# A change to a kernel

A Trainium2 kernel in raw Bass. Each change is traced through the code before it is run; then its result is given, and at the end why.

## The kernel

This version passes the check below. Parts that the changes do not touch are left out, as marked.

~~~python
from contextlib import ExitStack
import numpy as _np
import concourse.bass as bass
from concourse import mybir
F32 = mybir.dt.float32
BF16 = mybir.dt.bfloat16
ALU = mybir.AluOpType
ACT = mybir.ActivationFunctionType
AX = mybir.AxisListType
B, C, H, W = 4, 128, 64, 64
N = H * W
T = N // 128
BANK = 512
NB = N // BANK
ds = bass.ds
def columns(widths):
    at, out = 0, {}
    for name, width in widths:
        out[name] = slice(at, at + width)
        at += width
    return out, at
# ... lines 22 to 25 left out
def sparse_attention_layer(nc, x, w, weights_in, first_in, rest_in):
    CH = 1024
# ... lines 28 to 35 left out
    with ctx:
        sb = lambda name, shape, dt=F32: ctx.enter_context(nc.sbuf_tensor("l0_" + name, shape, dt))
        sem = lambda name: ctx.enter_context(nc.semaphore("l0_" + name))
# ... lines 39 to 64 left out
        ps = ctx.enter_context(nc.psum_tensor("l0_ps", [128, 8, BANK], F32))
# ... lines 66 to 82 left out
        def _(pool):
            with pool.Fori(0, B) as b:
                with pool.Fori(0, T // 2) as i:
                    for h in range(2):
                        pool.wait_ge(q_out, b * NB + NB)
                        pool.wait_ge(logits_mm, (b * T + i * 2 + h) * NC + NC)
                        nc.gpsimd.tensor_copy(qm[:, h, :], q[:, ds(i * 256 + h * 128, 128)]).then_inc(qm_ready, 1)
        @block.tensor
        def _(pe):
            pe.sem_inc(logits_mm, 2 * NC)
            pe.sem_inc(av_mm, AV_CREDIT)
            pe.wait_ge(weights_in, 16)
            pe.wait_ge(first_in, 16)
            with pe.Fori(0, B) as b:
                pe.wait_ge(banks_free, b + 1)
                for j in range(NB):
                    nc.tensor.matmul(ps[:, j, :], wt("q_w"), x[:, ds(b * N + j * BANK, BANK)], start=True,
# ... lines 100 to 123 left out
                for t in range(T):
                    ins = nc.tensor.matmul(ps[:, t // 4, (t % 4) * 128:(t % 4 + 1) * 128],
                                           rinv[:, t:t + 1].broadcast_to([128, 128]), ident, start=True, stop=True)
# ... lines 127 to 134 left out
                def step(new, old, h):
# ... lines 136 to 145 left out
                    def transpose(g):
# ... lines 147 to 149 left out
                        for j in range(4):
                            at = (4 * g + j) * 128
                            ins = nc.tensor.transpose(ps[:, 4 + g % 2, j * 128:(j + 1) * 128],
                                                      E[:, 1 - h, at:at + 128], ident)
# ... lines 154 to 164 left out
                    for work, a in PE_ORDER:
                        if work == "logit" and new is not None:
                            logit(a // 2, a % 2)
                        if work == "transpose" and old is not None:
                            transpose(a)
                        if work == "product" and old is not None:
                            product(a)
                step(0, None, 0)
                with pe.Fori(0, T // 2 - 1) as i:
# ... lines 174 to 178 left out
                for j in range(NB):
                    for tap in range(9):
                        dy, dx = tap // 3, tap % 3
                        at = L0_AT["lin_w"].start + tap * C
                        ins = nc.tensor.matmul(ps[:, j, :], w[:, at:at + C], y[:, 8 * j + dy:8 * j + dy + 8, dx:dx + W],
# ... lines 184 to 187 left out
        def _(act):
            act.sem_inc(even_out, 1)
            act.sem_inc(o_out, 2)
            act.wait_ge(weights_in, 16)
            act.wait_ge(border_zero, 1)
            with act.Fori(0, B) as b:
# ... lines 194 to 205 left out
                def step(new, old, h):
# ... lines 207 to 216 left out
                    def copy(g):
                        act.wait_ge([even_mm, odd_mm][g % 2], (b * T + old) * (G // 2) + g // 2 + 1)
                        act.wait_ge(av_mm, (b * T + old) * G + g - 1 + AV_CREDIT)
                        nc.scalar.activation(attnT[:, g % 2, :], ps[:, 4 + g % 2, :],
                                             ACT.Copy).then_inc([even_out, odd_out][g % 2], 1)
                    if new is not None:
                        if old is not None:
                            act.drain()
                        nc.scalar.activation(offsets[:, h, :], params[:, ds(new, 1), :].rearrange("p a b -> p (a b)"),
                                             ACT.Copy)
                        act.drain()
                    for work, a in [(relus, 0), (copy, 0), (relus, 1), (exps, 0), (exps, 1), (copy, 2), (relus, 2),
                                    (exps, 2), (copy, 4), (relus, 3), (copy, 5), (exps, 3), (copy, 7)]:
                        if (old if work == copy else new) is not None:
                            work(a)
                    if old is not None:
                        act.wait_ge(av_mm, (b * T + old) * G + G + AV_CREDIT)
                        nc.scalar.activation(y[:, ds(old * 2 + 1, 2), 1:W + 1],
                                             ps[:, 7 - h, 0:128].rearrange("p (a c) -> p a c", a=2),
                                             ACT.Copy).then_inc(o_out, 1)
                step(0, None, 0)
                with act.Fori(0, T // 2 - 1) as i:
# ... lines 239 to 248 left out
        def _(dve):
            dve.sem_inc(s_ready, 2)
            dve.sem_inc(mask_done, 2)
            dve.sem_inc(odd_out, 1)
            dve.sem_inc(residual_done, 2)
            dve.sem_inc(banks_free, 1)
# ... lines 255 to 257 left out
            with dve.Fori(0, B) as b:
                nc.vector.tensor_copy(xb, x[:, ds(b * N, N)]).then_inc(x_copied, 1)
                dve.wait_ge(q_out, b * NB + NB)
                nc.vector.tensor_tensor(qsq, q[:], q[:], ALU.mult).then_inc(q_squared, 1)
                for j in range(NB):
                    dve.wait_ge(v_mm, b * NB + j + 1)
                    nc.vector.tensor_tensor(vT[:, j * BANK:(j + 1) * BANK].rearrange("p (a c) -> p a c", a=4),
                                            ps[:, j, :].rearrange("p (a c) -> p a c", a=4),
                                            wt("v_b").unsqueeze(1).broadcast_to([128, 4, 128]),
# ... lines 267 to 294 left out
                nc.vector.tensor_tensor(wb[:].rearrange("p (t a) -> p t a", a=2), wb[:].rearrange("p (t a) -> p t a", a=2),
                                        wt("branch_b2").unsqueeze(1).broadcast_to([128, T, 2]), ALU.add)
# ... lines 297 to 307 left out
                def step(new, old, h):
# ... lines 309 to 324 left out
                    for work, a in [(exponents, 0), (copy, 1), (exponents, 1), (mask, 0), (mask, 1), (copy, 3),
                                    (exponents, 2), (mask, 2), (exponents, 3), (copy, 6), (mask, 3)]:
                        if (old if work == copy else new) is not None:
                            work(a)
                    if new is not None:
# ... lines 330 to 338 left out
                with dve.Fori(0, T // 2 - 1) as i:
# ... lines 340 to 343 left out
                for j in range(NB):
# ... lines 345 to 348 left out
                    part = x[:, ds(b * N + j * BANK, BANK)]
                    nc.vector.tensor_tensor(part, part, lin[:, j % 2, :], ALU.add).then_inc(residual_done, 1)
                dve.wait_ge(rest_in, 16)
                dve.sem_inc(banks_free, 1)
# ... lines 353 to 357 left out
PARTS = 3
SEL = 32
def scan_layer(nc, x, w, sel, weights_in, conv_weights):
    CH = 1024
    NC = N // CH
    CB = CH // BANK
# ... lines 364 to 366 left out
    with ctx:
        sb = lambda name, shape, dt=F32: ctx.enter_context(nc.sbuf_tensor("l1_" + name, shape, dt))
        sem = lambda name: ctx.enter_context(nc.semaphore("l1_" + name))
# ... lines 370 to 372 left out
        stack = sb("stack", [PARTS * SEL, 4, N], BF16)
        delta = sb("delta", [128, N])
        du = sb("du", [128, N])
        g = sb("g", [128, N])
        ring = sb("ring", [128, 10 * CH])
        slots = lambda at, n: ring[:, at * CH:(at + n) * CH].rearrange("p (s n) -> p s n", s=n)
        decay, h, hc, c_row = slots(0, 2), slots(2, 4), slots(6, 2), slots(8, 2)
# ... lines 380 to 383 left out
        dt_raw = du[0:R1, :]
        QT = N // 4
        soft = [du[:, i * QT:(i + 1) * QT] for i in range(3)]
        conv_raw = delta[:, 0:10 * C]
        carry = sb("carry", [128, S1])
# ... lines 389 to 393 left out
        ps = ctx.enter_context(nc.psum_tensor("l1_ps", [128, 8, BANK], F32))
        flat = lambda a, n: ps[:, a:a + n, :].rearrange("p a b -> p (a b)")
        b_row = [flat(0, CB), flat(2, CB)]
        c_psum = flat(4, CB)
        y_sum = flat(6, CB)
# ... lines 399 to 408 left out
        b_mm = sem("b_mm"); c_mm = sem("c_mm"); c_ready = sem("c_ready"); decay_ready = sem("decay_ready")
        inp_done = sem("inp_done"); scan_done = sem("scan_done"); hc_done = sem("hc_done"); sum_mm = sem("sum_mm")
# ... lines 411 to 413 left out
        def _(sp):
            sp.dma_start(conv_raw, conv_weights).then_inc(conv_in, 16)
            with sp.Fori(0, B) as b:
                for hf in range(2):
                    sp.wait_ge(parts_ready, b * 2 + hf + 1)
                    for grp in range(4):
                        for a in range(PARTS):
                            sp.dma_start(stack[a * SEL:(a + 1) * SEL, grp, hf * HALF:(hf + 1) * HALF],
                                         parts[grp * SEL:(grp + 1) * SEL, a, :]).then_inc(stack_in, 16)
        @block.tensor
        def _(pe):
            pe.sem_inc(sum_mm, 2)
            pe.wait_ge(weights_in, 32)
            pe.wait_ge(setup, 1)
            with pe.Fori(0, B) as b:
                pe.wait_ge(banks_free, b + 1)
                for j in range(NB):
                    nc.tensor.matmul(ps[:, j, :], wt("in_w"), x[:, ds(b * N + j * BANK, BANK)], start=True,
# ... lines 432 to 439 left out
                for t in range(T):
                    ins = nc.tensor.matmul(ps[:, t // 4, (t % 4) * 128:(t % 4 + 1) * 128],
                                           rstd[:, t:t + 1].broadcast_to([128, 128]), ident, start=True, stop=True)
# ... lines 443 to 455 left out
                def convolution(j):
                    pe.wait_ge(delta_out, b * NB + j + 1)
                    xs = x[:, ds(b * N, N)].rearrange("p (r c) -> p r c", c=W)
                    out = ps[:, j, :].rearrange("p (r c) -> p r c", c=W)
                    order = [(0, 0)] + [(dy, dx) for dy in (-1, 0, 1) for dx in (-1, 0, 1) if (dy, dx) != (0, 0)]
                    for n, (dy, dx) in enumerate(order):
# ... lines 462 to 479 left out
                def broadcast_B(c, m, grp, i, s):
                    pe.wait_ge(inp_done, unit + c * S1 + m + 1)
                    for k in range(CB):
                        ins = nc.tensor.matmul(b_row[s][:, k * BANK:(k + 1) * BANK], sel[:, ds(i * 128, 128)],
                                               stack[:, grp, c * CH + k * BANK:c * CH + (k + 1) * BANK], start=True,
                                               stop=True)
                    ins.then_inc(b_mm, 1)
                def broadcast_C(c, m, grp, i):
                    pe.wait_ge(c_ready, unit + c * S1 + m + 1)
                    for k in range(CB):
                        ins = nc.tensor.matmul(c_psum[:, k * BANK:(k + 1) * BANK], sel[:, ds(i * 128, 128)],
                                               stack[:, 2 + grp, c * CH + k * BANK:c * CH + (k + 1) * BANK], start=True,
                                               stop=True)
                    ins.then_inc(c_mm, 1)
                def add_state(c, m, s, start=False, stop=False):
                    pe.wait_ge(hc_done, unit + c * S1 + m + 5)
                    for k in range(CB):
                        ins = nc.tensor.matmul(y_sum[:, k * BANK:(k + 1) * BANK], ident,
                                               hc[:, s, k * BANK:(k + 1) * BANK], start=start, stop=stop)
# ... lines 499 to 503 left out
                for c in range(NC):
                    for m in range(LAG + 2):
# ... lines 506 to 510 left out
                        elif c:
# ... lines 512 to 514 left out
                        elif c:
                            last_of_group(c - 1, S1 - 1)
                    with pe.Fori(LAG + 2, SEL - 1, 2) as i:
# ... lines 518 to 528 left out
                    with pe.Fori(2, SEL - 1, 2) as i:
# ... lines 530 to 544 left out
        def _(act):
            act.sem_inc(c_ready, 1)
# ... lines 547 to 549 left out
            with act.Fori(0, B) as b:
# ... lines 551 to 591 left out
                for c in range(NC):
                    with act.Fori(0, S1 - 1, 2) as n:
                        for s in range(2):
                            count = (b * NC + c) * S1 + n + s
                            act.wait_ge(scan_done, count + 1)
                            nc.scalar.activation(decay[:, s, :], delta[:, c * CH:(c + 1) * CH], ACT.Exp,
                                                 scale=wt("A")[:, ds(n + s, 1)]).then_inc(decay_ready, 1)
                            act.wait_ge(c_mm, count + 1)
                            act.wait_ge(hc_done, count + 3)
                            nc.scalar.activation(c_row[:, s, :], c_psum, ACT.Copy).then_inc(c_ready, 1)
        @block.gpsimd
        def _(pool):
            pool.sem_inc(hc_done, 4)
            with pool.Fori(0, B * NC * S1 - 3, 4) as n:
                for s in range(4):
                    pool.wait_ge(c_ready, n + s + 2)
                    pool.wait_ge(scan_done, n + s + 3)
                    pool.wait_ge(sum_mm, n + s + 1)
                    nc.gpsimd.tensor_tensor(hc[:, s % 2, :], h[:, s, :], c_row[:, s % 2, :], ALU.mult).then_inc(hc_done, 1)
        @block.vector
        def _(dve):
            dve.sem_inc(banks_free, 1)
            dve.sem_inc(bc_free, 1)
            dve.sem_inc(soft_free, 1)
            dve.sem_inc(inp_done, 2)
            dve.sem_inc(scan_done, 2)
            dve.sem_inc(y_out, 1)
            dve.sem_inc(stack_in, 16)
# ... lines 620 to 628 left out
            nc.vector.tensor_tensor(taps[:], conv_raw[:, C:].rearrange("p (t c) -> p t c", c=C),
                                    conv_raw[:, 0:C].unsqueeze(1).broadcast_to([128, 9, C]), ALU.mult).then_inc(taps_ready, 1)
            with dve.Fori(0, B) as b:
# ... lines 632 to 652 left out
                def split(hf):
# ... lines 654 to 661 left out
                    dve.sem_inc(parts_ready, 1)
                    dve.sem_inc(bc_free, 1)
                nc.vector.memset(carry[:], 0.0)
# ... lines 665 to 677 left out
                nc.vector.tensor_tensor(du[:], delta[:], u, ALU.mult)
# ... lines 679 to 688 left out
                dve.sem_inc(prep_done, 1)
                unit = b * NC * S1
                def state_input(c, m, s):
                    dve.wait_ge(b_mm, unit + c * S1 + m + 1)
                    dve.wait_ge(hc_done, unit + c * S1 + m + 1)
                    dve.wait_ge(inp_done, unit + c * S1 + m + 2)
                    nc.vector.tensor_tensor(h[:, s, :], du[:, c * CH:(c + 1) * CH], b_row[s % 2], ALU.mult)\
                        .then_inc(inp_done, 1)
                def scan(c, m, s):
                    dve.wait_ge(inp_done, unit + c * S1 + m + 3)
                    dve.wait_ge(decay_ready, unit + c * S1 + m + 1)
                    nc.vector.tensor_tensor_scan(h[:, s, :], decay[:, s % 2, :], h[:, s, :], carry[:, ds(m, 1)],
                                                 ALU.mult, ALU.add).then_inc(scan_done, 1)
                def keep(c, m, s):
                    dve.wait_ge(scan_done, unit + c * S1 + m + 3)
                    nc.vector.tensor_scalar(carry[:, ds(m, 1)], h[:, s, CH - 1:CH], 1.0, None, ALU.mult)
                def add_y(c):
                    dve.wait_ge(sum_mm, unit + c * S1 + S1 + 2)
                    part = g[:, c * CH:(c + 1) * CH]
                    nc.vector.tensor_tensor(part, part, y_sum, ALU.add).then_inc(y_out, 1)
                for c in range(NC):
                    for m in range(4):
                        state_input(c, m, m)
                        for lag, run in ((1, scan), (2, keep)):
                            if m >= lag:
                                run(c, m - lag, m - lag)
                            elif c:
# ... lines 716 to 718 left out
                    with dve.Fori(4, S1 - 3, 4) as m:
                        for s in range(4):
                            state_input(c, m + s, s)
                            scan(c, m + s - 1, (s - 1) % 4)
                            keep(c, m + s - 2, (s - 2) % 4)
                scan(NC - 1, S1 - 1, 3)
                add_y(NC - 1)
                for j in range(NB):
                    dve.wait_ge(out_mm, b * NB + j + 1)
                    part = x[:, ds(b * N + j * BANK, BANK)]
                    nc.vector.tensor_tensor(part, part, ps[:, j, :], ALU.add)
                dve.drain()
                dve.sem_inc(banks_free, 1)
L2_WEIGHTS = [("h_w", C), ("f_w", 1), ("g_w", 1), ("h_b", C), ("f_b", 1), ("g_b", 1)]
L2_AT, L2_WIDTH = columns(L2_WEIGHTS)
def rank_one_attention_layer(nc, x, w, weights_in, loads):
    BANK_ORDER = [*range(1, NB), 0]
    ctx = ExitStack()
    with ctx:
        sb = lambda name, shape, dt=F32: ctx.enter_context(nc.sbuf_tensor("l2_" + name, shape, dt))
        sem = lambda name: ctx.enter_context(nc.semaphore("l2_" + name))
# ... lines 740 to 754 left out
        ps = ctx.enter_context(nc.psum_tensor("l2_ps", [128, 8, BANK], F32))
# ... lines 756 to 761 left out
        def _(sp):
            for to, at, signal in loads:
                sp.dma_start(to, at).then_inc(signal, 16)
        @block.tensor
        def _(pe):
            pe.sem_inc(tile_mm, 2)
            pe.wait_ge(weights_in, 16)
            with pe.Fori(0, B) as b:
                for j in BANK_ORDER:
# ... lines 771 to 778 left out
                    nc.tensor.matmul(ps[:, j, :], wt("g_w").broadcast_to([128, 128]),
                                     x[:, ds(b * N + j * BANK, BANK)], start=True, stop=True).then_inc(g_mm, 1)
# ... lines 781 to 798 left out
                with pe.Fori(1, T - 2, 2) as t:
# ... lines 800 to 803 left out
                pe.sem_inc(tile_mm, 1)
        @block.scalar
        def _(act):
            act.wait_ge(weights_in, 16)
            with act.Fori(0, B) as b:
# ... lines 809 to 813 left out
                with act.Fori(0, T - 1, 2) as t:
                    for s in range(2):
                        act.wait_ge(tile_mm, b * T + t + s + 1)
                        nc.scalar.activation(E[:, s, :], g[:], ACT.Exp, scale=f[:, ds(t + s, 1)],
                                             bias=neg_max[:, ds(t + s, 1)],
                                             accum_out=zsum[:, s:s + 1]).then_inc(exp_ready, 1)
        @block.vector
        def _(dve):
            dve.sem_inc(bank_free, NB)
            dve.wait_ge(weights_in, 16)
            with dve.Fori(0, B) as b:
                nc.vector.tensor_copy(xb[:], x[:, ds(b * N, N)]).then_inc(xb_ready, 1)
# ... lines 826 to 843 left out
                for n, j in enumerate(BANK_ORDER):
                    dve.wait_ge(h_mm, b * NB + n + 1)
                    nc.vector.tensor_tensor(hT[:, j * BANK:(j + 1) * BANK].rearrange("p (a c) -> p a c", a=4),
                                            ps[:, j, :].rearrange("p (a c) -> p a c", a=4),
                                            wt("h_b").unsqueeze(1).broadcast_to([128, 4, C]), ALU.add).then_inc(h_out, 1)
                with dve.Fori(0, T - 1, 2) as t:
                    for s in range(2):
# ... lines 851 to 853 left out
                        nc.vector.tensor_scalar(hs[:, s, :], hT[:, ds((t + s) * C, C)], zinv[:, s:s + 1], None,
                                                ALU.mult).then_inc(hs_ready, 1)
                for j in range(NB):
                    dve.wait_ge(sum_mm, b * NB + j + 1)
                    part = x[:, ds(b * N + j * BANK, BANK)]
# ... lines 859 to 861 left out
TI = DI // 128
S3 = 16
# ... lines 864 to 868 left out
L3_WEIGHTS = [("u_w", DI), ("z_w", DI), ("bc_w", TI * (DT_AT + R3)), ("dtr_w", DI), ("out_w", DI), ("ident", C),
              ("A", TI * S3), ("conv_b", TI), ("dtr_b", TI), ("D", TI), ("gn_w", 1), ("gn_b", 1),
              ("group_mean", C), ("below_top", 2)]
L3_AT, L3_WIDTH = columns(L3_WEIGHTS)
def two_way_scan_layer(nc, xp, w, conv_rows, sel, weights_in, out):
    L = B * N
    CH = BANK
    NCH = L // CH
    UNITS = S3 * TI
# ... lines 878 to 888 stand in the diff
        col = lambda name, i, n=1: w[:, L3_AT[name].start + i:L3_AT[name].start + i + n]
        taps = sb("taps", [128, K3, DI])
        ring = sb("ring", [128, 24 * CH])
        slots = lambda at, n: ring[:, at * CH:(at + n) * CH].rearrange("p (s n) -> p s n", s=n)
        decay, h, hc, c_row = slots(0, DS), slots(DS, 8), slots(16, 4), slots(20, 4)
        u = sb("u", [128, 2, TI, CH])
        gate = sb("gate", [128, 2, TI, CH])
        delta = sb("delta", [128, 2, TI, CH])
        du = sb("du", [128, 2, TI, CH])
        stack = sb("stack", [PARTS * SEL, 2, CH], BF16)
        z1, z2, z3 = (sb(f"z{i}", [128, TI, CH]) for i in (1, 2, 3))
        gated = sb("gated", [128, TI, CH])
# ... lines 901 to 912 stand in the diff
        bc_mm = sem("bc_mm"); dt_out = sem("dt_out"); high = sem("high"); rest_ready = sem("rest_ready")
# ... lines 914 to 920 stand in the diff
        def chunks(engine, body):
            for d in range(2):
                first = d * NCH
                body(first, 0, d, 0, d - 1 if d else None, (d, 1), (d, 2))
                with engine.Fori(0, NCH // 2 - 2) as i:
                    body(i * 2 + (first + 1), 1, d, i * 2 + 1, d, (d, i * 2 + 2), (d, i * 2 + 3))
                    body(i * 2 + (first + 2), 0, d, i * 2 + 2, d, (d, i * 2 + 3), (d, i * 2 + 4))
                turn = (lambda n: (1, n)) if d == 0 else (lambda n: None)
                body(first + NCH - 3, 1, d, NCH - 3, d, (d, NCH - 2), (d, NCH - 1))
                body(first + NCH - 2, 0, d, NCH - 2, d, (d, NCH - 1), turn(0))
                body(first + NCH - 1, 1, d, NCH - 1, d, turn(0), turn(1))
# ... lines 932 to 946 stand in the diff
                def prep_u(K, d, c, e, some=range(K3)):
                    at = (c - (NCH - 1)) * -CH if d else c * CH
                    if 0 in some:
                        pe.wait_ge(delta_out, K * TI + e + 1)
                    for k in some:
                        shift = PAD - k if d else k - PAD
                        ins = nc.tensor.matmul([even, odd][e], taps[:, k, e * 128:(e + 1) * 128],
                                               xp[:, ds(at + (PAD + shift), CH)], start=k == 0, stop=k == K3 - 1)
                    if K3 - 1 in some:
                        ins.then_inc(u_mm, 1)
                def prep_z(K, d, c):
                    at = (c - (NCH - 1)) * -CH if d else c * CH
                    for e in range(TI):
                        pe.wait_ge(u_out, K * TI + e + 1)
                        nc.tensor.matmul([even, odd][e], col("z_w", e * 128, 128), xp[:, ds(at + PAD, CH)], start=True,
                                         stop=True).then_inc(z_mm, 1)
                def prep_bc(K, p):
                    pe.wait_ge(gate_out, K * TI + TI)
                    for e in range(TI):
                        ins = nc.tensor.matmul(odd[0:DT_AT + R3, :], col("bc_w", e * (DT_AT + R3), DT_AT + R3),
                                               u[:, p, e, :], start=e == 0, stop=e == TI - 1)
                    ins.then_inc(bc_mm, 1)
                def prep_delta(K):
                    pe.wait_ge(dt_out, K + 1)
                    for e in range(TI):
                        if e == 0:
                            if not isinstance(K, int) or K:
                                pe.wait_ge(recon_ready, K)
                        else:
                            pe.wait_ge(rest_ready, K + 1)
                        nc.tensor.matmul([even, odd][e],
                                         w[DT_AT:DT_AT + R3, L3_AT["dtr_w"].start + e * 128:L3_AT["dtr_w"].start + (e + 1) * 128],
                                         dt_raw, start=True, stop=True).then_inc(delta_mm, 1)
                def broadcasts(K, n, p):
                    if n == 0:
                        pe.wait_ge(stack_ready, K + 1)
# ... lines 983 to 991 stand in the diff
                    for e in range(TI):
                        pe.wait_ge(hc_done, K * UNITS + (n * TI + e + 9))
                        nc.tensor.matmul(y_sum[:, e, :], ident, hc[:, (n * TI + e) % 4, :], start=n == 0,
                                         stop=n == S3 - 1).then_inc(sum_mm, 1)
                def project(K):
                    pe.wait_ge(gated_ready, K + 2)
                    for e in range(TI):
# ... lines 999 to 1001 left out
                def body(K, p, d, c, prev_d, after, later):
                    for n in range(S3):
                        broadcasts(K, n, p)
                        if n >= LAG:
                            add_state(K, n - LAG)
                        elif prev_d is not None:
                            add_state(K - 1, S3 + n - LAG)
                        if after is not None:
                            if n < K3:
                                prep_u(K + 1, *after, 1, [n])
                            if n == 4:
                                prep_z(K + 1, *after)
                            if n == N_BC:
                                prep_bc(K + 1, 1 - p)
                            if n == N_DELTA:
                                prep_delta(K + 1)
                        if n >= S3 - K3 and later is not None:
                            prep_u(K + 2, *later, 0, [n - (S3 - K3)])
                        if n == 5 and prev_d is not None:
                            if after is not None:
                                pe.wait_ge(gate_out, (K + 1) * TI + 1)
                            project(K - 1)
                pe.sem_inc(sum_mm, 4)
# ... lines 1025 to 1032 left out
                chunks(pe, body)
                for n in range(S3 - LAG, S3):
                    add_state(2 * NCH - 1, n)
                project(2 * NCH - 1)
            @block.scalar
            def _(act):
                def silus(K, p):
                    for e in range(TI):
                        act.wait_ge(u_mm, K * TI + e + 1)
                        if not isinstance(K, int) or K:
                            act.wait_ge(gated_ready, K)
                        nc.scalar.activation(u[:, p, e, :], [even, odd][e], ACT.Silu,
                                             bias=col("conv_b", e)).then_inc(u_out, 1)
# ... lines 1046 to 1053 stand in the diff
                    act.wait_ge(rest_ready, K + 1)
                    nc.scalar.activation(part[:], rest[:], ACT.Copy).then_inc(middle, 1)
                def deltas(K, p):
                    for e in range(TI):
                        act.wait_ge(delta_mm, K * TI + e + 1)
                        nc.scalar.activation(delta[:, p, e, :], [even, odd][e], ACT.Identity,
                                             bias=col("dtr_b", e)).then_inc(delta_out, 1)
                    act.drain()
                    nc.scalar.activation(z1[:], delta[:, p, :, :], ACT.Abs)
                    act.drain()
                    nc.scalar.activation(z1[:], z1[:], ACT.Exp, scale=-1.0).then_inc(exp_ready, 1)
# ... lines 1065 to 1107 stand in the diff
                for n in range(AHEAD):
                    decays(0, n, 0)
                chunks(act, body)
            @block.gpsimd
            def _(pool):
                def input_rate(K, p):
# ... lines 1114 to 1132 stand in the diff
                input_rate(0, 0)
                chunks(pool, body)
            @block.vector
            def _(dve):
                def split_rest(K):
                    dve.wait_ge(high, K + 1)
                    nc.vector.scalar_tensor_tensor(out=rest[:], in0=part[:], scalar=col("below_top", 0)[0:PARTS * SEL, :],
                                                   in1=odd[0:PARTS * SEL, :], op0=ALU.mult,
                                                   op1=ALU.add).then_inc(rest_ready, 1)
                def split_last(K, p):
                    dve.wait_ge(middle, K + 1)
                    nc.vector.scalar_tensor_tensor(out=stack[:, p, :], in0=part[:],
# ... lines 1145 to 1154 left out
                    part_d = delta[:, p, :, :]
                    nc.vector.scalar_tensor_tensor(out=part_d, in0=part_d, scalar=0.0, in1=z2[:], op0=ALU.max, op1=ALU.add)
                def soft_d(K, p):
                    dve.drain()
                    part_d = delta[:, p, :, :]
                    nc.vector.tensor_tensor(part_d, part_d, z3[:], ALU.add).then_inc(delta_ready, 1)
                def state_input(K, s, p):
                    if s == 0:
# ... lines 1163 to 1176 stand in the diff
                    dve.wait_ge(out_mm, K + 1)
                    for e in range(TI):
                        ins = nc.vector.scalar_tensor_tensor(out=gated[:, e, :], in0=u[:, p, e, :], scalar=col("D", e),
                                                             in1=y_sum[:, e, :], op0=ALU.mult, op1=ALU.add)
                    ins.then_inc(y_out, 1)
                    dve.drain()
                    nc.vector.tensor_tensor(gated[:], gated[:], gate[:, p, :, :], ALU.mult).then_inc(gated_ready, 1)
                def result(K, d, c):
                    dve.wait_ge(out_mm, K + 2)
                    dve.wait_ge(recon_stored, K * 16 + 16)
                    if d == 0:
                        nc.vector.tensor_copy(recon[:], even).then_inc(recon_ready, 1)
                    else:
                        dve.wait_ge(recon_loaded, (K - NCH) * 16 + 16)
                        nc.vector.tensor_tensor(recon[:], loaded[:], even, ALU.add).then_inc(recon_ready, 1)
                        dve.drain()
# ... lines 1193 to 1208 stand in the diff
                            if s == 13:
                                result(K - 1, prev_d, c)
                        if after is not None:
                            if s == 2 * N_BC + 2:
                                split_rest(K + 1)
                            if s == 2 * N_BC + 5:
                                split_last(K + 1, 1 - p)
                            if s == 2 * N_DELTA + 4:
                                soft_a(K + 1)
                            if s == 2 * N_DELTA + 5:
                                soft_b(K + 1)
                            if s == 2 * N_DELTA + 7:
                                soft_c(K + 1, 1 - p)
                            if s == 2 * N_DELTA + 8:
                                soft_d(K + 1, 1 - p)
                dve.sem_inc(inp_done, 4)
                dve.sem_inc(scan_done, DS)
                dve.sem_inc(y_out, 1)
                dve.sem_inc(gated_ready, 1)
                dve.sem_inc(recon_ready, 1)
                dve.sem_inc(out_mm, 1)
                dve.sem_inc(loaded_used, 1)
                dve.sem_inc(recon_stored, 16)
# ... lines 1232 to 1234 left out
                nc.vector.memset(carry[:], 0.0)
                dve.wait_ge(A_ready, 1)
                nc.vector.tensor_scalar(wt("A"), wt("A"), -1.0, None, ALU.mult).then_inc(setup, 1)
                split_rest(0)
                split_last(0, 0)
                soft_a(0)
                soft_b(0)
                soft_c(0, 0)
# ... lines 1243 to 1249 stand in the diff
        NF = L // FC
        agg = sb("agg", [128, B, 2])
        dev = sb("dev", [128, B])
        gmean = sb("gmean", [128, B])
        scale = sb("scale", [128, B])
        shift = sb("shift", [128, B])
        std = sb("std", [128, B])
# ... lines 1257 to 1262 left out
        with nc.Block() as block:
            @block.sync
            def _(sp):
                for i in range(2):
                    sp.dma_start(buf[:, i, :], recon_dram[:, i * FC:(i + 1) * FC]).then_inc(buf_in[i], 16)
                for i in range(NF):
                    sp.wait_ge(res_done, i + 1)
                    b, k = i * FC // N, i * FC % N
                    sp.dma_start(out.rearrange("b c h w -> b c (h w)")[b, :, k:k + FC], res[:, i % 2, :])\
                        .then_inc(stored[i % 2], 16)
                    if i + 2 < NF:
                        sp.dma_start(buf[:, i % 2, :], recon_dram[:, (i + 2) * FC:(i + 3) * FC])\
                            .then_inc(buf_in[i % 2], 16)
                for i in range(2):
                    sp.wait_ge(stored[i], 16 * (NF // 2))
# ... lines 1278 to 1323 left out
def network(nc, x_in, w0, w1, conv1, w2, w3, conv3, select, out):
    with ExitStack() as ctx:
        sb = lambda name, shape, dt=F32: ctx.enter_context(nc.sbuf_tensor(name, shape, dt))
        sem = lambda name: ctx.enter_context(nc.semaphore(name))
        xp = sb("xp", [128, B * N + 2 * PAD])
        x = xp[:, PAD:PAD + B * N]
        sel = sb("sel", [PARTS * SEL, SEL * 128], BF16)
# ... lines 1331 to 1334 left out
        with nc.sbuf_tensor("w0_sb", [128, L0_WIDTH], F32) as w0_sb:
            with nc.Block() as block:
                @block.sync
                def _(sp):
                    samples = x_in.rearrange("b c h w -> c b (h w)")
                    sp.dma_start(x[:, 0:N], samples[:, 0, :]).then_inc(first_in, 16)
                    sp.dma_start(w0_sb[:], w0).then_inc(w_in[0], 16)
                    sp.dma_start(x[:, N:].rearrange("c (b n) -> c b n", b=B - 1), samples[:, 1:, :]).then_inc(rest_in, 16)
                    sp.dma_start(w1_sb[:], w1).then_inc(w_in[1], 16)
                    sp.dma_start(sel[:], select).then_inc(w_in[1], 16)
                    sp.dma_start(w2_sb[:], w2).then_inc(w_in[2], 16)
# ... lines 1346 to 1351 left out
        scan_layer(nc, x, w1_sb, sel, w_in[1], conv1)
# ... lines 1353 to 1355 left out
        two_way_scan_layer(nc, xp, w3_sb, conv3_sb, sel, w_in[3], out)
def packed(at, width, entries):
    w = _np.zeros((128, width), _np.float32)
    for name, shift, block in entries:
        first = at[name].start + shift
# ... lines 1361 to 1364 left out
def rows(a, n=128):
    return _np.broadcast_to(a[None, :], (n, a.shape[0]))
# ... lines 1367 to 1387 left out
def layer3_arrays(Win, conv_w, conv_b, Wx, Wdt, bdt, A_log, D, Wout, gn_w, gn_b):
    entries = [("u_w", 0, Win[:DI].T), ("z_w", 0, Win[DI:].T), ("gn_w", 0, column(gn_w)),
               ("gn_b", 0, column(gn_b)), ("ident", 0, _np.eye(128))]
    for e in range(TI):
        own = slice(e * 128, (e + 1) * 128)
        for a in range(PARTS):
            entries.append(("bc_w", e * (DT_AT + R3) + a * SEL, Wx[R3:, own].T))
        entries += [("bc_w", e * (DT_AT + R3) + DT_AT, Wx[:R3, own].T), ("out_w", e * 128, Wout[:, own].T), ("A", e * S3, A_log[own]),
                    ("conv_b", e, column(conv_b[own])), ("dtr_b", e, column(bdt[own])), ("D", e, column(D[own]))]
# ... lines 1397 to 1412 left out
def kernel(**inputs):
    import concourse.bacc as _bacc
    from concourse.bass_utils import run_bass_kernel_spmd as _run
    own = lambda layer: {k[len(layer) + 1:]: _np.asarray(v) for k, v in inputs.items() if k.startswith(layer)}
    w1, conv1 = layer1_arrays(**own("L1_conv"))
    w3, conv3 = layer3_arrays(**own("L3_conv"))
    arrays = {"x_in": _np.asarray(inputs["x"]), "w0": layer0_arrays(**own("L0_conv")), "w1": w1, "conv1": conv1,
              "w2": layer2_arrays(**own("L2_conv")), "w3": w3, "conv3": conv3, "one_hots": one_hot_rows()}
    arrays = {name: _np.ascontiguousarray(a) for name, a in arrays.items()}
    nc = _bacc.Bacc("TRN2", target_bir_lowering=False, num_devices=1)
    args = [nc.dram_tensor(name, a.shape, mybir.dt.from_np(a.dtype), kind="ExternalInput").ap()
            for name, a in arrays.items()]
    out = nc.dram_tensor("out", (B, C, H, W), F32, kind="ExternalOutput").ap()
# ... lines 1426 to 1428 left out
~~~

## The check

Each version is built for the chip and then run in the instruction-level simulator with its race detector on. The run must end, and the outputs must be finite and agree with the reference within bounds. A version can fail by a data race, a semaphore race, a deadlock, NaN or inf, wrong values, a read of memory that it has not written, or a refusal by the build. The simulator fills memory that was never written with NaN and refuses most reads of bytes that still belong to an earlier tile.

## Change 1, to the kernel above

~~~diff
--- before.py
+++ after.py
@@ -878,11 +878,13 @@
     LAG = 3
     AHEAD = 2
     DS = 8
+    CS = 4
     N_BC, N_DELTA = 7, 10
     ctx = ExitStack()
     with ctx:
         sb = lambda name, shape, dt=F32: ctx.enter_context(nc.sbuf_tensor("l3_" + name, shape, dt))
         sem = lambda name: ctx.enter_context(nc.semaphore("l3_" + name))
+        rows_dram = nc.dram_tensor("l3_rows_dram", [2 * NCH * 2 * S3, CH], F32, kind="Internal").ap()
         recon_dram = nc.dram_tensor("l3_recon_dram", [128, L], F32, kind="Internal").ap()
         wt = lambda name: w[:, L3_AT[name]]
         ident = wt("ident")
@@ -901,12 +903,13 @@
         dt_raw = sb("dt_raw", [128, CH])[DT_AT:DT_AT + R3, :]
         rest = sb("rest", [PARTS * SEL, CH])
         part = sb("part", [PARTS * SEL, CH], BF16)
+        rows_sb = sb("rows_sb", [2 * S3, 2, CH])
         recon = sb("recon", [128, CH])
         loaded = sb("loaded", [128, CH])
         carry = sb("carry", [128, UNITS])
         stats = sb("stats", [128, L // BANK, 6])
         ps = ctx.enter_context(nc.psum_tensor("l3_ps", [128, 8, BANK], F32))
-        b_psum, c_psum, y_sum = ps[:, 0:2, :], ps[:, 2:4, :], ps[:, 4:6, :]
+        b_psum, x_in, y_sum = ps[:, 0:2, :], ps[:, 2:4, :], ps[:, 4:6, :]
         even, odd = ps[:, 6, :], ps[:, 7, :]
         setup = sem("setup"); A_ready = sem("A_ready")
         u_mm = sem("u_mm"); u_out = sem("u_out"); z_mm = sem("z_mm"); gate_out = sem("gate_out")
@@ -914,7 +917,8 @@
         middle = sem("middle"); stack_ready = sem("stack_ready")
         delta_mm = sem("delta_mm"); delta_out = sem("delta_out"); exp_ready = sem("exp_ready"); ln_ready = sem("ln_ready")
         delta_ready = sem("delta_ready"); du_ready = sem("du_ready")
-        b_mm = sem("b_mm"); c_mm = sem("c_mm"); c_ready = sem("c_ready"); decay_ready = sem("decay_ready")
+        rows_out = sem("rows_out"); rows_stored = sem("rows_stored"); c_in = [sem(f"c_in_{i}") for i in range(CS)]
+        b_mm = sem("b_mm"); decay_ready = sem("decay_ready")
         inp_done = sem("inp_done"); scan_done = sem("scan_done"); hc_done = sem("hc_done"); sum_mm = sem("sum_mm")
         y_out = sem("y_out"); gated_ready = sem("gated_ready"); out_mm = sem("out_mm"); recon_ready = sem("recon_ready")
         recon_stored = sem("recon_stored"); recon_loaded = sem("recon_loaded"); loaded_used = sem("loaded_used")
@@ -932,15 +936,38 @@
         with nc.Block() as block:
             @block.sync
             def _(sp):
-                with sp.Fori(0, NCH) as c:
-                    sp.wait_ge(recon_ready, c + 2)
-                    sp.dma_start(recon_dram[:, ds(c * CH, CH)], recon[:]).then_inc(recon_stored, 16)
-                sp.wait_ge(recon_stored, 16 * NCH + 16)
-                with sp.Fori(0, NCH) as c:
-                    sp.wait_ge(loaded_used, c + 1)
-                    sp.dma_start(loaded[:], recon_dram[:, ds((c - (NCH - 1)) * -CH, CH)]).then_inc(recon_loaded, 16)
-                    sp.wait_ge(recon_ready, c + (NCH + 2))
-                    sp.dma_start(recon_dram[:, ds((c - (NCH - 1)) * -CH, CH)], recon[:]).then_inc(recon_stored, 16)
+                def store_rows(K, p):
+                    sp.wait_ge(rows_out, K + 1)
+                    sp.dma_start(rows_dram[ds(K * 2 * S3, 2 * S3), :], rows_sb[:, p, :]).then_inc(rows_stored, 16)
+                def load_c(K, n):
+                    if n == 0:
+                        sp.wait_ge(rows_stored, K * 16 + 16)
+                    sp.wait_ge(hc_done, K * UNITS + (n * TI + 2))
+                    sp.dma_start(c_row[:, n % CS, :], rows_dram[ds(K * 2 * S3 + (S3 + n), 1), :].broadcast_to([128, CH]))\
+                        .then_inc(c_in[n % CS], 16)
+                def place(d, c):
+                    return (c - (NCH - 1)) * -CH if d else c * CH
+                def load_recon(K, d, c):
+                    sp.wait_ge(loaded_used, K - (NCH - 1))
+                    sp.wait_ge(recon_stored, K * 16 + 16)
+                    sp.dma_start(loaded[:], recon_dram[:, ds(place(d, c), CH)]).then_inc(recon_loaded, 16)
+                def store_recon(K, d, c):
+                    sp.wait_ge(recon_ready, K + 2)
+                    sp.dma_start(recon_dram[:, ds(place(d, c), CH)], recon[:]).then_inc(recon_stored, 16)
+                def body(K, p, d, c, prev_d, after, later):
+                    c_prev = c - 1 if prev_d == d else NCH - 1
+                    for n in range(S3):
+                        load_c(K, n)
+                        if n == 5 and prev_d == 1:
+                            load_recon(K - 1, prev_d, c_prev)
+                        if n == 11 and prev_d is not None:
+                            store_recon(K - 1, prev_d, c_prev)
+                        if n == 12 and after is not None:
+                            store_rows(K + 1, 1 - p)
+                store_rows(0, 0)
+                chunks(sp, body)
+                load_recon(2 * NCH - 1, 1, NCH - 1)
+                store_recon(2 * NCH - 1, 1, NCH - 1)
                 sp.wait_ge(recon_stored, 2 * 16 * NCH + 16)
             @block.tensor
             def _(pe):
@@ -983,9 +1010,6 @@
                     pe.wait_ge(inp_done, K * UNITS + (n * TI + 2))
                     nc.tensor.matmul(b_psum[:, n % 2, :], sel[:, n * 128:(n + 1) * 128], stack[:, p, :], start=True,
                                      stop=True).then_inc(b_mm, 1)
-                    pe.wait_ge(c_ready, K * S3 + (n + 1))
-                    nc.tensor.matmul(c_psum[:, n % 2, :], sel[:, (S3 + n) * 128:(S3 + n + 1) * 128], stack[:, p, :],
-                                     start=True, stop=True).then_inc(c_mm, 1)
                 def add_state(K, n):
                     if n == 0:
                         pe.wait_ge(y_out, K + 1)
@@ -1046,8 +1070,11 @@
                     for e in range(TI):
                         act.wait_ge(z_mm, K * TI + e + 1)
                         nc.scalar.activation(gate[:, p, e, :], [even, odd][e], ACT.Silu).then_inc(gate_out, 1)
-                def splits(K):
+                def splits(K, p):
                     act.wait_ge(bc_mm, K + 1)
+                    if not isinstance(K, int) or K > 1:
+                        act.wait_ge(rows_stored, K * 16 - 16)
+                    nc.scalar.activation(rows_sb[:, p, :], odd[0:2 * S3, :], ACT.Copy).then_inc(rows_out, 1)
                     nc.scalar.activation(part[:], odd[0:PARTS * SEL, :], ACT.Copy).then_inc(high, 1)
                     nc.scalar.activation(dt_raw, odd[DT_AT:DT_AT + R3, :], ACT.Copy).then_inc(dt_out, 1)
                 def split_again(K):
@@ -1065,43 +1092,42 @@
                 def logs():
                     act.drain()
                     nc.scalar.activation(z2[:], z1[:], ACT.Ln, bias=1.0).then_inc(ln_ready, 1)
-                def decays(K, n, p):
+                def decays(K, n, p, kept=None):
                     if n == 0:
                         act.wait_ge(delta_ready, K + 1)
                     for e in range(TI):
                         s = n * TI + e
                         act.wait_ge(scan_done, K * UNITS + (s + 1))
+                        if kept is not None:
+                            at = 0 if kept else CH - 1
+                            j = (s - DS) % UNITS
+                            nc.scalar.activation(carry[:, j:j + 1], h[:, s % DS, at:at + 1], ACT.Copy)
                         nc.scalar.activation(decay[:, s % DS, :], delta[:, p, e, :], ACT.Exp,
                                              scale=col("A", e * S3 + n)).then_inc(decay_ready, 1)
-                def c_copy(K, n):
-                    act.wait_ge(c_mm, K * S3 + (n + 1))
-                    act.wait_ge(hc_done, K * UNITS + (n * TI + 2))
-                    nc.scalar.activation(c_row[:, n % 4, :], c_psum[:, n % 2, :], ACT.Copy).then_inc(c_ready, 1)
                 def body(K, p, d, c, prev_d, after, later):
+                    own = d if after is not None and after[0] == d else None
                     for n in range(S3):
-                        c_copy(K, n)
                         if n + AHEAD < S3:
-                            decays(K, n + AHEAD, p)
+                            decays(K, n + AHEAD, p, own if n + AHEAD >= DS // TI else d if prev_d == d else None)
                         elif after is not None:
-                            decays(K + 1, n + AHEAD - S3, 1 - p)
+                            decays(K + 1, n + AHEAD - S3, 1 - p, own)
                         if after is not None:
                             if n == 3:
                                 silus(K + 1, 1 - p)
                             if n == N_BC:
-                                splits(K + 1)
+                                splits(K + 1, 1 - p)
                             if n == N_BC + 1:
                                 split_again(K + 1)
                             if n == N_DELTA:
                                 deltas(K + 1, 1 - p)
                             if n == N_DELTA + 1:
                                 logs()
-                act.sem_inc(c_ready, 2)
                 act.sem_inc(delta_out, TI)
                 act.wait_ge(weights_in, 32)
                 nc.scalar.activation(wt("A"), wt("A"), ACT.Exp).then_inc(A_ready, 1)
                 act.wait_ge(setup, 1)
                 silus(0, 0)
-                splits(0)
+                splits(0, 0)
                 split_again(0)
                 deltas(0, 0)
                 logs()
@@ -1114,19 +1140,15 @@
                     pool.wait_ge(delta_ready, K + 1)
                     nc.gpsimd.tensor_tensor(du[:, p, :, :], delta[:, p, :, :], u[:, p, :, :], ALU.mult).then_inc(du_ready, 1)
                 def body(K, p, d, c, prev_d, after, later):
-                    last = 0 if d else CH - 1
                     for n in range(S3):
                         for e in range(TI):
                             s = n * TI + e
                             if e == 0:
-                                pool.wait_ge(c_ready, K * S3 + (n + 3))
+                                pool.wait_ge(c_in[n % CS], K * (S3 // CS * 16) + (n // CS + 1) * 16)
                             pool.wait_ge(sum_mm, K * UNITS + (s + 1))
                             pool.wait_ge(scan_done, K * UNITS + (s + 1 + DS))
-                            ins = nc.gpsimd.tensor_tensor(hc[:, s % 4, :], h[:, s % 8, :], c_row[:, n % 4, :], ALU.mult)
-                            if after is not None and after[0] == d:
-                                ins = nc.gpsimd.tensor_scalar(carry[:, s:s + 1], h[:, s % 8, last:last + 1], 1.0, None,
-                                                              ALU.mult)
-                            ins.then_inc(hc_done, 1)
+                            nc.gpsimd.tensor_tensor(hc[:, s % 4, :], h[:, s % DS, :], c_row[:, n % CS, :], ALU.mult)\
+                                .then_inc(hc_done, 1)
                         if n == 13 and after is not None:
                             input_rate(K + 1, 1 - p)
                 pool.sem_inc(hc_done, 8)
@@ -1163,14 +1185,15 @@
                         dve.wait_ge(du_ready, K + 1)
                     if s % TI == 0:
                         dve.wait_ge(b_mm, K * S3 + (s // TI + 1))
-                    dve.wait_ge(hc_done, K * UNITS + (s + 1))
-                    nc.vector.tensor_tensor(h[:, s % 8, :], du[:, p, s % TI, :], b_psum[:, s // TI % 2, :], ALU.mult)\
+                    dve.wait_ge(scan_done, K * UNITS + (s - 1 + DS))
+                    nc.vector.tensor_tensor(x_in[:, s % 2, :], du[:, p, s % TI, :], b_psum[:, s // TI % 2, :], ALU.mult)\
                         .then_inc(inp_done, 1)
                 def scan(K, s, d):
                     order = slice(None, None, -1) if d else slice(None)
                     dve.wait_ge(inp_done, K * UNITS + (s + 5))
                     dve.wait_ge(decay_ready, K * UNITS + (s + 1))
-                    nc.vector.tensor_tensor_scan(h[:, s % 8, order], decay[:, s % DS, order], h[:, s % 8, order],
+                    dve.wait_ge(hc_done, K * UNITS + (s + 1))
+                    nc.vector.tensor_tensor_scan(h[:, s % DS, order], decay[:, s % DS, order], x_in[:, s % 2, order],
                                                  carry[:, s:s + 1], ALU.mult, ALU.add).then_inc(scan_done, 1)
                 def gating(K, p):
                     dve.wait_ge(sum_mm, K * UNITS + (UNITS + 4))
@@ -1193,16 +1216,15 @@
                         nc.vector.bn_stats(stats[:, ds((K - (2 * NCH - 1)) * -1, 1), :], recon[:])
                         dve.sem_inc(loaded_used, 1)
                 def body(K, p, d, c, prev_d, after, later):
+                    if prev_d is not None and prev_d != d:
+                        dve.drain()
+                        nc.vector.memset(carry[:], 0.0)
+                        dve.drain()
                     for s in range(UNITS):
-                        state_input(K, s, p)
-                        if s:
-                            scan(K, s - 1, d)
-                        elif prev_d is not None:
-                            scan(K - 1, UNITS - 1, prev_d)
-                        if s == 0 and prev_d is not None and prev_d != d:
-                            dve.drain()
-                            nc.vector.memset(carry[:], 0.0)
-                            dve.drain()
+                        if s % TI == 0:
+                            for e in range(TI):
+                                state_input(K, s + e, p)
+                        scan(K, s, d)
                         if prev_d is not None:
                             if s == 4:
                                 gating(K - 1, 1 - p)
@@ -1243,7 +1265,6 @@
                 soft_d(0, 0)
                 chunks(dve, body)
                 last = 2 * NCH - 1
-                scan(last, UNITS - 1, 1)
                 gating(last, 1)
                 result(last, 1, None)
         FC = 2048
~~~

### Trace

1. The diff, hunk by hunk.
- Adds `CS = 4` and `rows_dram`, 64 chunks of 32 rows by 512.
- Adds `rows_sb` [32, 2, 512] fp32; PSUM banks 2-3 become `x_in` instead of `c_psum`.
- Semaphores: adds `rows_out`, `rows_stored`, four `c_in`; drops `c_mm`, `c_ready`.
- SP: rewritten per chunk with `store_rows`, `load_c`, `load_recon`, `store_recon`.
- PE: loses the C broadcast.
- ACT: `splits` gains a copy to `rows_sb`; `decays` gains a carry copy; `c_copy` goes.
- Pool: waits on `c_in`, loses the carry write.
- DVE: `state_input` writes `x_in`; `scan` reads it and writes `h`; the loop runs inputs in pairs, and the memset moves to the body's start.

2. Constants. L = 16384, CH = 512, NCH = 32. Layer 3 has two 128-channel blocks (`[even, odd][e]`, banks 4:6), so TI = 2 and UNITS = 32. SEL = 32 = 2·S3. Credits: `hc_done` 8, `scan_done` 8, `inp_done` 4, `sum_mm` 4.

3. C path, data. `layer3_arrays` puts `Wx[R3:]` at `a * SEL`, so `odd[0:32]` holds B in rows 0-15 and C in 16-31. ACT copies those to `rows_sb[:, p]`; SP stores them at row K·32; `load_c` reads row K·32 + 16 + n, which is C row n, in full fp32. Every byte is written under its name first: `rows_out` K+1 gates the store, and `rows_stored` K·16+16 gates the first load. Later loads follow that wait on the same SP queue.

4. Can a partial DMA satisfy `rows_stored`? `store_rows(K+1)` is issued at n = 12 of body K, after load n = 0 waited for store K in full. One store is in flight at a time. ACT's `K * 16 - 16` for slot reuse means stores 0..K-2: K = 2 waits 16, store 0. K = 0 and 1 skip the wait and use fresh slots. Closed.

5. `c_in` counts. Each slot gets four loads of 16 a chunk, 64. Pool waits K·64 + (n//4+1)·16: K=0 n=0 gives 16; K=0 n=4 gives 32 on slot 0; K=63 n=15 gives 4032+64 = 4096, the total. SP waits `hc_done` K·32 + 2n + 2, real 2n−6, so units through 2n−7 = 2(n−4)+1: both users of the slot are done. Those users waited for the previous load, so one load per semaphore is in flight, the condition the Trainium skill's DMA page sets. For n = 0..3 of K = 0 the wait is 2..8, met by credit.

6. PSUM x_in. `state_input` waits `scan_done` K·32 + s + 7, real s − 1, so scan s−2 is complete and bank 2 + s%2 is free. K=0 s=0 needs 7, below the credit. `scan` waits `inp_done` K·32+s+5, real s+1, so input s has landed. Only DVE now touches banks 2-3. Operands: `state_input` has `du` in SBUF and one PSUM input; `scan` has `decay` in SBUF and `x_in` in PSUM, carry a pointer scalar. The Trainium skill's PSUM page allows VectorE one PSUM tensor input and 4-byte writes. The reversed slice applies to all three scan operands alike.

7. h slot. `scan` s overwrites `h[:, s % 8]`. It waits `hc_done` K·32+s+1, real s−7, so Pool has finished unit s−8. The other reader is ACT's carry copy from the same slot, issued before decay s on ACT. Does `decay_ready` K·32+s+1 cover it? ScalarE is strict FIFO by the Trainium skill, and the increment sits on the later activation's completion, so the earlier copy's read has ended. Closed.

8. Carry values. At decay s, ACT has waited `scan_done` K·32+s+1, real s−7: scan s−8 is complete and the copy takes j = (s−8)%32. s=8 gives j=0 of chunk K; s=0 gives j=24 of chunk K−1. `own` is used for n+2 ≥ 4 (s ≥ 8) and for the next chunk's s = 0..3; s = 4..7 use `prev_d == d`. All match the chunk owning the value. With kept = 0 the `is not None` test holds and `at` = 511; direction 1 gives 0. Scan (K+1, j) reads it after `decay_ready` (K+1)·32+j+1, later than the decay at K·32+j+8. The write follows scan (K, j)'s read through `scan_done`.

9. Turn at K = 32. Chunk 31 has `own` None, and `prev_d == d` is false for chunk 32's s = 4..7, so nothing is saved across. ACT's last write, j=31 of chunk 30, precedes decay (31, 7), which DVE has waited for. The memset stands between drains after scan (31, 31), and the next ACT carry write waits for scan (32, 0). Ordered.

10. Removed waits. ACT lost `hc_done`; could `deltas(K+1)` overwrite `delta` under Pool's `input_rate(K-1)`? That raises `du_ready`, DVE waits for it before chunk K−1's inputs, and ACT follows scans: closed. `split_last(K+1)` rewrites `stack[1-p]` after DVE saw chunk K's `b_mm`, following every chunk K−1 broadcast on PE. The `rows_sb` copy of `odd` ends before `high`, which gates `rest_ready` and PE's rewrite of `odd`.

11. Deadlock. SP at n = 11 waits for `result(K-1)`, at DVE s = 13; that needs no C load past n = 11. At n = 12 it waits for ACT's `splits` at n = 7, whose decays need scans through 11, and PE n = 7, whose `add_state(K, 4)` needs units 8-9. `split_rest` at s = 16 now follows scan 16, needing decays n = 8, made at ACT n = 6. `split_last` at 19 needs decays 9, before `splits`. `soft_d` at 28 needs decays 14, ACT n = 12, ahead of decays (K+1, 0). `gating` at s = 4 needs `b_mm` n = 2, issued before `add_state(K-1, 15)`. No cycle.

12. Recon. `load_recon(32)` needs `loaded_used` 1, a credit, and `recon_stored` 528 = 16 + 32·16. K = 63 needs 32 = 1 + 31. Places: c−1, or 31 at the turn. The final wait of 1040 matches 64 stores plus credit.

13. Space. `rows_sb` adds 4096 bytes a partition. Printed layer 3 buffers with `xp`, `sel` and this one come to about 188 KiB without weights. Layer 1's printed buffers with those two already take about 192 KiB and fit, so growth looks affordable; exact weight widths are partly left out.

14. The riskiest new access is ACT's carry copy from `h`, closed by `scan_done` before it and `decay_ready` behind it. No fault stands; residual risk lies in the DRAM row broadcast and allocation. A pass is expected.

Verdict before the run: it passes the check (chance of passing: 85 in 100).

### Result

The version passed the check. It also gave the right result on a Trainium2 chip.

## Why change 1 passed

A near version failed with a data race:

~~~text
PsumBankConflict: PSUM bank conflict (core 0): DVE READ(l3_ps) and the earlier Activation READ(l3_ps) both use PSUM bank 7, partitions 0-31, and nothing orders them: the earlier instruction is Activation instruction #4480 and engine DVE is only synchronized with Activation instructions through #4479.
Prior Instruction I-8469 : ACT Activation out=[dt.float32@l3_rows_sb_set:[[1024, 32], [1, 512]]] in=[dt.float32@l3_ps_set+3584:[[4096, 32], [1, 512]], 0, 1, 0] func=ActivationFunctionType.Copy  update:S[l3_rows_out]++1
[cut]
~~~

From that version to this one:

~~~diff
--- before.py
+++ after.py
@@ -1073,8 +1073,8 @@
                 def splits(K, p):
                     act.wait_ge(bc_mm, K + 1)
-                    nc.scalar.activation(part[:], odd[0:PARTS * SEL, :], ACT.Copy).then_inc(high, 1)
                     if not isinstance(K, int) or K > 1:
                         act.wait_ge(rows_stored, K * 16 - 16)
                     nc.scalar.activation(rows_sb[:, p, :], odd[0:2 * S3, :], ACT.Copy).then_inc(rows_out, 1)
+                    nc.scalar.activation(part[:], odd[0:PARTS * SEL, :], ACT.Copy).then_inc(high, 1)
                     nc.scalar.activation(dt_raw, odd[DT_AT:DT_AT + R3, :], ACT.Copy).then_inc(dt_out, 1)
                 def split_again(K):
~~~

The easiest place to break was PSUM bank 7, `odd`. The change adds a third ScalarE read of it in `splits`, beside those into `part` and `dt_raw`: the copy of `odd[0:2 * S3, :]` into `rows_sb`. VectorE's `split_rest` reads `odd[0:PARTS * SEL, :]` and waits only `dve.wait_ge(high, K + 1)`.

In this version the `rows_sb` copy comes first, and `high` is raised by the later copy into `part`. ScalarE is strict FIFO by the Trainium skill's PSUM page, so `high` also covers the earlier read.

The near version issued the `part` copy first. `high` then released VectorE while the `rows_sb` copy could still be reading. The message names that pair: a DVE read of `l3_ps` against Activation instruction #4480, which writes `l3_rows_sb_set` and raises `l3_rows_out`, with DVE synchronized only through #4479. That #4479 is the `part` copy is likely; the DVE instruction, likely `split_rest`, is cut.

The deciding rule is the message's, and the PSUM page agrees: two different engines reading one bank and quadrant at once collide, reads against reads included.

The copy to `dt_raw` still follows `high`. It reads `odd` from partition `DT_AT`, whose value is not printed; the simulator's pass reports no conflict there.

The trace in hindsight. The forecast was right. Step 10 decided it: "The `rows_sb` copy of `odd` ends before `high`" is the order that the near version lacks. The step tied it to `rest_ready` and PE's rewrite, and did not name VectorE's own read in `split_rest` as the collision at stake. Step 14 ranked the carry copy as the riskiest access instead. 

Recounted: `c_in` ends at 4032 + 64 = 4096, the last store total is 1040, and decay 0 of a chunk saves state 24 of the chunk before when both run in the same direction.

Step 13 rested on left-out weight widths, and step 14 left the DRAM row broadcast and allocation in doubt. The build and the run settle both for this version.

To carry over. When a ScalarE read of a PSUM bank is added beside one that signals VectorE to read the same bank and quadrant, check that the signal sits on the last ScalarE read of that bank and quadrant, since two reads collide too.
